# A change to a kernel

A Trainium2 kernel in raw Bass. Each change is traced through the code before it is run; then its result is given, and at the end why.

## The inputs

The reference program's inputs, by name, type and shape:

~~~text
L0_attn_x: float32 [4, 1024, 256]
L0_attn_w_qkv: float32 [768, 256]
L0_attn_w_proj: float32 [256, 256]
L0_attn_b_proj: float32 [256]
L0_attn_q_gamma: float32 [16]
L0_attn_q_beta: float32 [16]
L0_attn_k_gamma: float32 [16]
L0_attn_k_beta: float32 [16]
L0_ffn_w_gate: int32 [768, 256]
L0_ffn_w_up: int32 [768, 256]
L0_ffn_w_down: int32 [256, 768]
L1_attn_w_qkv: float32 [256, 768]
L1_attn_w_out: float32 [256, 256]
L1_attn_head_scales: float32 [8]
L1_ffn_norm_weight: float32 [256]
L1_ffn_router_weight: float32 [16, 256]
L1_ffn_router_bias: float32 [16]
L1_ffn_fc1_weight: float32 [12, 1024, 256]
L1_ffn_fc1_bias: float32 [12, 1024]
L1_ffn_fc2_weight: float32 [12, 256, 1024]
L1_ffn_fc2_bias: float32 [12, 256]
L1_ffn_constant_vectors: float32 [2, 256]
~~~

## The kernel

This version passes the check below. Parts that the changes do not touch are left out, as marked.

~~~python
from contextlib import ExitStack
import numpy as np
import concourse.bass as bass
from concourse import mybir
F32 = mybir.dt.float32
BF16 = mybir.dt.bfloat16
I32 = mybir.dt.int32
U32 = mybir.dt.uint32
ALU = mybir.AluOpType
ACT = mybir.ActivationFunctionType
AX = mybir.AxisListType
P = 128
BATCH, SEQ, DIM = 4, 1024, 256
# ... lines 14 to 18 left out
TPK = BLK // P
# ... lines 20 to 30 left out
QK_COLS = 2 * H0 * D0
# ... lines 32 to 40 left out
C_COLS = C_SPARE + TPK
# ... lines 42 to 63 left out
class Alloc:
    def __init__(self, nc, ctx, phase):
        self.nc, self.ctx, self.phase = nc, ctx, phase
        self.sems = []
        ctx.callback(self.clear)
    def sb(self, name, shape, dt=F32):
        return self.ctx.enter_context(self.nc.sbuf_tensor(f"{self.phase}_{name}", shape, dt))
    def ps(self, name, shape, dt=F32):
        return self.ctx.enter_context(self.nc.psum_tensor(f"{self.phase}_{name}", shape, dt))
# ... lines 73 to 80 left out
        self.nc, self.phase, self.end = nc, phase, nc.sbuf_usable_end // 32 * 32
    def sb(self, name, shape, dt=F32):
        self.end -= -(-int(np.prod(shape[1:])) * mybir.dt.size(dt) // 32) * 32
        return self.nc.alloc_sbuf_tensor_at(f"{self.phase}_{name}", shape, dt, offset=self.end)
def phase_qkv0(nc, d, keep, stacks):
    with ExitStack() as ctx:
# ... lines 87 to 107 left out
        vaug = a.sb("vaug", [P, 4, H0, VS0])
# ... lines 109 to 132 left out
        def _(sp):
            sp.dma_start(wT[:], d["L0_wqkvT"].rearrange("(c p) n -> p c n", p=P)).then_inc(w_in, 16)
            def load(b, h):
                if b > 0:
                    sp.wait_ge(v_ready, (b - 1) * TPB + (h + 1) * TPK)
                src = d["xT"][:, bass.ds(b * SEQ + h * BLK, BLK)].rearrange("(c p) n -> p c n", p=P)
                sp.dma_start(xT[:, h], src).then_inc(x_in[h], 16)
            def store(b, h, pieces=1):
                for k in range(pieces):
# ... lines 142 to 145 left out
                    src = parts[:, h].bitcast(F32).rearrange("p s k n -> p (s k) n")[:, :, at]
                    sp.dma_start(dst, src).then_inc(parts_out[h], 16)
# ... lines 148 to 168 left out
            for h in range(2):
                sp.wait_ge(parts_out[h], 16 * (BATCH + 1 + h))
        @block.gpsimd
        def _(pool):
            pool.memset(eps[:], QK0_EPS).then_inc(eps_set, 1)
            pool.memset(vaug[:], 0.0).then_inc(vaug_zero, 1)
            pool.wait_ge(vaug_zero, 1)
            pool.memset(vaug[:, :, :, D0:D0 + 1], 1.0).then_inc(vaug_set, 1)
# ... lines 177 to 194 left out
        def _(pe):
# ... lines 196 to 216 left out
            def turn(b, t):
# ... lines 218 to 247 left out
        def _(act):
# ... lines 249 to 255 left out
            def steps(b, lo, hi):
                for k in range(lo, hi):
# ... lines 258 to 273 left out
                    if k < TPB:
# ... lines 275 to 283 left out
                        act.dma_start(d["v0"][bass.ds(b * SEQ + k * P, P), :],
                                      vaug[:, k % 4].rearrange("p h c -> p (h c)")).then_inc(v_out[k % 4], 16)
# ... lines 286 to 289 left out
        def _(dve):
            half = D0 // 2
            dve.wait_ge(w_in, 16)
            for c in range(CD):
                last = dve.tensor_reduce(wmean[:, c], wT[:, c, 0:QK_COLS].rearrange("p (h c) -> p h c", c=D0),
                                         AX.X, ALU.add)
            last.then_inc(prep, 1)
# ... lines 297 to 299 left out
            for c in range(CD):
                w = wT[:, c, 0:QK_COLS].rearrange("p (h c) -> p h c", c=D0)
                last = dve.tensor_tensor(w, w, wmean[:, c].unsqueeze(2).to_broadcast([P, 2 * H0, D0]), ALU.subtract)
            last.then_inc(centred, 1)
# ... lines 304 to 307 left out
            for g in (gb, gbs):
                last = dve.tensor_scalar(g[:, 0:2], g[:, 0:2], float(D0) ** -0.5, None, ALU.mult)
            last.then_inc(prep, 1)
# ... lines 311 to 365 left out
class Shared:
# ... lines 367 to 370 left out
        def sb(name, kb, shape, dt=F32):
            return nc.alloc_sbuf_tensor_at("x_" + name, shape, dt, offset=top + kb * 1024)
# ... lines 373 to 388 left out
        self.v1 = [sb(f"v1{i}", 16 + 4 * i, [P, TPB, G1, VS1]) for i in range(2)]
# ... lines 390 to 395 left out
    def load_sums(self, sp, d, n):
        tok, i = slice(n * BLK, (n + 1) * BLK), n % 2
        sums = d["att0"].rearrange("g (j r) n -> (g j) r n", r=VS0)
        for c in range(CD):
            heads = slice(c * self.HEADS, (c + 1) * self.HEADS)
            sp.dma_start(self.sums[:, i, c], sums[heads, 0:D0, tok]).then_inc(self.sums_in[i], 16)
# ... lines 402 to 412 left out
class Stacks0:
# ... lines 414 to 426 left out
    def load(self, sp, d, b, hg, what="qkv"):
        tok = bass.ds(b * SEQ, SEQ)
        for name, stack, side, first_blk in (("q", self.q, 0, 0), ("k", self.k, 1, QK_BLK // 2)):
            if name not in what:
                continue
            for s, pair in enumerate(PAIRS1):
                rows = d["halves0"][pair[side] * QK_BLK + first_blk + hg // 2, (hg % 2) * 64:(hg % 2) * 64 + 64, tok]
                for r, heads in enumerate(rows.rearrange("(j r p) n -> r p j n", r=R0, p=D0)[r] for r in range(R0)):
                    at = r * ROWS0 + s * D0
                    sp.dma_start(stack[hg][at:at + D0].bitcast(F32), heads).then_inc(self.qk_in[hg], 16)
        if "v" in what:
            src = d["v0"][tok, hg * G0 * VS0:(hg + 1) * G0 * VS0].rearrange("(t p) c -> p t c", p=P)
            sp.dma_start(self.v[hg][:].rearrange("p t j c -> p t (j c)"), src).then_inc(self.v_in[hg], 16)
def phase_attention0(nc, d, keep, weights, stacks, shared):
    HALVES = SEQ // BLK
    ROUNDS = HALVES * TPB
    UNITS = ROUNDS * G0
# ... lines 444 to 446 left out
    STEPS = HALVES * HALF_STEPS
    GROUPS = BATCH * HG0
# ... lines 449 to 457 left out
    BUFS = HG0
# ... lines 459 to 485 left out
    def quarters_through(k):
        last = units_of(k)[-1] if k >= 0 else -1
# ... lines 488 to 491 left out
    def values_after(k):
        v, end, found = quarters_through(k - 1), quarters_through(k), []
# ... lines 494 to 498 left out
    def copied_after(half):
        end = UNITS // HALVES if half == 0 else 0
# ... lines 501 to 505 left out
    with ExitStack() as ctx:
# ... lines 507 to 520 left out
        PO = a.ps("PO", [P, BLK])
# ... lines 522 to 541 left out
        def _(sp):
# ... lines 543 to 550 left out
            def store(g, half):
                b, hg = g // HG0, g % HG0
                sp.wait_ge(out_copied, g * HALVES + half + 2)
                last = (g, half) == (GROUPS - 1, HALVES - 1)
                sp.dma_start(d["att0"][hg, :, b * SEQ + half * BLK:b * SEQ + (half + 1) * BLK], outT[:, half])\
                  .then_inc(shared.last_stored if last else out_stored[half], 16)
            stacks.load(sp, d, 0, 1)
            rows(0)
            for g in range(GROUPS):
# ... lines 560 to 564 left out
                if g > 0 and (g - 1) // HG0 + 1 < BATCH:
                    sp.wait_ge(pv_done, g * ROUNDS + RING // G0)
                    stacks.load(sp, d, (g - 1) // HG0 + 1, (g - 1) % HG0)
                if g == GROUPS - 2:
                    sp.wait_ge(shares_out, 16)
                    sp.wait_ge(pv_done, g * ROUNDS + RING // G0)
# ... lines 571 to 598 left out
        def _(pool):
# ... lines 600 to 602 left out
            for i in range(BUFS):
                for r in range(R0):
                    pool.dma_start(kst[i][r * ROWS0 + K:r * ROWS0 + KM].bitcast(F32),
                                   ones[:].to_broadcast([HALVES1, PAIRS0, SEQ])).then_inc(ones_set, 16)
            pool.memset(zero[:], 0.0).then_inc(zeroed, 1)
            pool.wait_ge(setup, 1)
            def cut_maxima(u):
# ... lines 610 to 615 left out
                pool.tensor_tensor(mhalves[:, half, :, 1], maxima[:, half], mhalves[:, half, :, 0], ALU.subtract).then_inc(m_cut, 1)
# ... lines 617 to 745 left out
        def _(act):
# ... lines 747 to 756 left out
            def copy_out(g, half):
                act.wait_ge(pv_done, g * ROUNDS + (half + 1) * TPB + RING // G0)
                act.wait_ge(out_stored[half], g * 16 + 16)
                act.activation(outT[:, half], PO[:], ACT.Copy).then_inc(out_copied, 1)
            def unit(g, s):
                act.wait_ge(scores, g * UNITS + s + 1)
                if s % G0 == 0:
                    act.wait_ge(pv_done, g * ROUNDS + s // G0 + 1)
# ... lines 765 to 777 left out
        def _(dve):
# ... lines 779 to 802 left out
            dve.wait_ge(weights.low, len(weights.shapes))
# ... lines 804 to 808 left out
            for c in range(CD):
                dve.wait_ge(shared.weighed, 2 + c)
                dve.tensor_tensor(att2T[:, 1, c], att[:, c], att2T[:, 0, c].bitcast(F32), ALU.subtract).then_inc(shared.weighed, 1)
# ... lines 812 to 815 left out
H1, D1 = 8, 32
G1 = 2
HG1 = H1 // G1
VS1 = 64
HPS = SEQ // BLK
# ... lines 821 to 831 left out
class Layer0Weights:
# ... lines 833 to 838 left out
    def raw_buffers(self, a):
# ... lines 840 to 844 left out
        self.w_in, self.scaled, self.geo_step, self.cut, self.low = (
            a.sem("w_" + n) for n in ("in", "scaled", "geo_step", "cut", "low"))
# ... lines 847 to 852 left out
    def fetch_scales(self, pool, d):
        row = d["L1_attn_head_scales"].rearrange("(o n) -> o n", o=1)
        pool.dma_start(self.hscale[:], row.to_broadcast([P, H1])).then_inc(self.w_in, 16)
    def prepare(self, pool, const, part):
# ... lines 857 to 862 left out
        if part == 1:
            dirs = const[:, C_DIRS:C_DIRS + 24].rearrange("p (h c) -> p h c", c=3)
            wq = [raw["qkv"][:, c, 0:DIM].rearrange("p (h c) -> p h c", c=D1) for c in range(CD)]
            for c in range(CD):
                last = pool.tensor_tensor(geo[:, c], wq[c][:, :, 0:3], dirs, ALU.mult)
            last.then_inc(self.geo_step, 1)
            pool.wait_ge(self.geo_step, 1)
            pool.tensor_tensor(dot[:], geo[:, :, :, 0], geo[:, :, :, 1], ALU.add)
            for c in range(CD):
                q = raw["qkv"][:, c, 0:DIM]
                last = pool.tensor_scalar(q, q, float(1.0 / np.sqrt(D1)), None, ALU.mult)
            last.then_inc(self.geo_step, 1)
# ... lines 875 to 880 left out
            for c in range(CD):
                last = pool.tensor_tensor(geo[:, c], dirs, dot[:, c].unsqueeze(2).to_broadcast([P, H1, 3]), ALU.mult)
            last.then_inc(self.geo_step, 1)
            pool.wait_ge(self.geo_step, 5)
            for c in range(CD):
                last = pool.tensor_tensor(wq[c][:, :, 0:3], wq[c][:, :, 0:3], geo[:, c], ALU.add)
            last.then_inc(self.geo_step, 1)
            pool.wait_ge(self.geo_step, 6)
        if part == 2:
            pool.wait_ge(self.scaled, len(self.WHOLE))
            for n in names:
                pool.tensor_copy(self.halves[n][:, 0], raw[n][:]).then_inc(self.cut, 1)
        for k, n in enumerate(names):
            if part == 3 + k // 2:
                pool.wait_ge(self.cut, k + 1)
# ... lines 896 to 899 left out
def phase_ffn0(nc, d, keep, weights, shared):
    with ExitStack() as ctx:
        a = Alloc(nc, ctx, "c")
        const = keep["const"]
        ident = const[:, C_IDENT:C_IDENT + P]
        bproj = shared.bproj
        wproj, wgate, wup, wdown, wqkv = (weights.halves[name] for name in ("proj", "gate", "up", "down", "qkv"))
        eps, warm = a.sb("eps", [P, 1]), a.sb("warm", [P, 1])
        sums, shares, xin, sums_in, xin_in = shared.sums, shared.shares, shared.xin, shared.sums_in, shared.xin_in
        LATE_TOKENS = slice((BATCH - 1) * SEQ, TOKENS)
        totals = a.sb("totals", [P, SEQ // shared.CUTS])
# ... lines 911 to 919 left out
        x2 = a.sb("x2", [P, 2, TPK, DIM])
        x2T = a.sb("x2T", [P, HALVES1, CD, BLK], F32R)
        stats = a.sb("stats", [P, 2, TPK, 6])
        moments = a.sb("moments", [P, 2, TPK, 2])
# ... lines 924 to 930 stand in the diff
        PO = [a.ps(f"PO{i}", [P, BLK]) for i in range(2)]
        QK = [PG[0], PG[1], PU[0], PU[1]]
        prep, vset = a.sem("prep"), a.sem("vset")
# ... lines 934 to 944 left out
        block = ctx.enter_context(nc.Block())
        @block.sync
        def _(sp):
            def step(b, h):
                if now := lagged(b, h, 0):
# ... lines 950 to 956 left out
                    if n == BLOCKS - HPS:
# ... lines 958 to 963 left out
                if (b, h) == (BATCH - 1, HPS):
                    for i in range(HPS):
                        sp.wait_ge(v_out[i], 16 + 16)
                    sp.wait_ge(halves_out, 16 * (1 + HPS))
                    sp.wait_ge(S["weighed"], BLOCKS)
                    load_keys1(sp, d, 0, shared.q1, shared.k1, shared.q1_in)
                    sp.wait_ge(S["summed1"], BLOCKS * TPK)
                    load_values1(sp, d, 0, shared.v1[0], shared.v1_in)
                if now := lagged(b, h, 2):
# ... lines 973 to 979 stand in the diff
                sp.wait_ge(S["lo_done"], BLOCKS * 4 + k + 1)
                sp.dma_start(d["qk1"].rearrange("(s k) p n -> k p s n", k=4)[k][:, :, TOKENS - BLK:TOKENS], halves[:, :, k])\
                  .then_inc(shared.ffn_stored, 16)
            for s in (x2_out, v_out):
                sp.wait_ge(s[0], 16 * BATCH + 16)
                sp.wait_ge(s[1], 16 * BATCH)
            sp.wait_ge(halves_out, 16 * BLOCKS)
        @block.gpsimd
        def _(pool):
            pool.memset(eps[:], LN_EPS).then_inc(prep, 1)
            for i in range(2):
                last = pool.memset(vaug[:, i], 0.0)
# ... lines 992 to 998 stand in the diff
                    n, i, new = now
                    pool.wait_ge(xin_in[i], b * 16 + 16)
                    pool.tensor_tensor(xin[:, i], xin[:, i], bproj[:].unsqueeze(1).to_broadcast([P, TPK, DIM]),
                                       ALU.add).then_inc(shared.biased, 1)
                if now := lagged(b, h, 1):
                    n, i, new = now
                    for k in range(HC):
                        pool.wait_ge(S["h_high"], n * HC + k + 1)
                        pool.tensor_tensor(hT[:, 1, k], hidden[:, k % 2], hT[:, 0, k].bitcast(F32), ALU.subtract)\
# ... lines 1008 to 1010 left out
        def _(pe):
            def turn(out, src, count):
                for c in range(CD):
                    for t in range(TPK):
                        mm = pe.transpose(out[c][:, t * P:(t + 1) * P], src[:, t, c * P:(c + 1) * P], ident)
# ... lines 1016 to 1097 left out
        def _(act):
# ... lines 1099 to 1106 left out
            def high_halves(n, xT, banks, name):
                for c in range(CD):
                    act.wait_ge(S[name + "_turned"], n * CD + c + 1)
                    act.activation(xT[:, 0, c], banks[c][:], ACT.Copy).then_inc(S[name + "_high"], 1)
            def step(b, h):
                gated = lagged(b, h, 1)
                for k in range(HC):
                    if k == 3 and (now := lagged(b, h, 2)):
                        high_halves(now[0], x2T, TR, "x2")
# ... lines 1116 to 1127 left out
                if now := lagged(b, h, 2):
                    n, i, new = now
                    act.wait_ge(v_out[i], stored(b, h, 2))
                    if n == 0:
# ... lines 1132 to 1138 stand in the diff
                    deviation(0, i, n, "aggr1", "std1")
                    high_halves(n, x1T, PG, "x1")
                if now := lagged(b, h, 1):
                    n, i, new = now
                    deviation(1, i, n, "aggr2", "std2")
                if now := lagged(b, h, 2):
# ... lines 1145 to 1152 stand in the diff
                        act.dma_start(d["qk1"][:, :, tok].rearrange("a p n -> p a n"),
                                      halves[:].rearrange("p s k n -> p (s k) n")).then_inc(halves_out, 16)
            block_pipeline(act, step, LAG)
        @block.vector
        def _(dve):
# ... lines 1158 to 1163 left out
            def moments_of(which, src, n, count, done):
                for t in range(TPK):
                    dve.wait_ge(S[count], n * TPK + t + 1)
                    dve.bn_stats(stats[:, which, t], src[:, t]).then_inc(S["stat" + done], 1)
# ... lines 1168 to 1171 left out
            def norm(which, src, out, n, done, x_done):
# ... lines 1173 to 1175 left out
                for t in range(TPK):
                    dve.tensor_scalar(out[:, t], src[:, t], moments[:, which, t, 0:1], rstd[:, which, t:t + 1],
                                      ALU.subtract, ALU.mult).then_inc(S[x_done], 1)
# ... lines 1179 to 1191 left out
            def step(b, h):
# ... lines 1193 to 1209 left out
                if now := lagged(b, h, 0):
                    n, i, new = now
                    dve.wait_ge(shared.biased, n + 1)
                    for t in range(TPK):
                        dve.wait_ge(S["projected"], n * TPK + t + 1)
                        dve.tensor_tensor(s1[:, t], xin[:, i, t], PO[t % 2][:, 0:DIM], ALU.add).then_inc(S["summed1"], 1)
                    moments_of(0, s1[:], n, "summed1", "1")
                if now := lagged(b, h, 2):
                    n, i, new = now
                    dve.wait_ge(halves_out, n * 16 + 16)
                    for k in range(4):
# ... lines 1221 to 1223 left out
                        dve.tensor_tensor(halves[:, 1, k], QK[k][:], halves[:, 0, k], ALU.subtract)\
# ... lines 1225 to 1229 left out
                for t in range(TPK):
                    if t == TPK // 2 and (other := lagged(b, h, 0)):
                        low_halves(other[0], x1T, [bank[:] for bank in PG], "x1")
                    if now:
                        n, i, new = now
                        dve.wait_ge(S["downed"], n * TPK + t + 1)
                        dve.tensor_tensor(s2[:, t], x1[:, i, t], PO[t % 2][:, 0:DIM], ALU.add).then_inc(S["summed2"], 1)
                if now:
                    moments_of(1, s2[:], now[0], "summed2", "2")
                if now := lagged(b, h, 1):
                    n, i, new = now
                    dve.wait_ge(x2_out[i], stored(b, h, 1))
                    norm(1, s2[:], x2[:, i], n, "2", "x2_done")
# ... lines 1243 to 1246 left out
def load_keys1(sp, d, g, q, k, arrived):
    hg, tok = g % HG1, slice(g // HG1 * SEQ, (g // HG1 + 1) * SEQ)
    for stack, side, first_blk in ((q, 0, 0), (k, 1, 2)):
# ... lines 1250 to 1259 stand in the diff
SLOTS = E * CAP
SUM_ROWS = TOKENS + CAP
NOWHERE = float(2 * SLOTS)
class Routed:
    def __init__(self, nc, ctx):
        a = Alloc(nc, ctx, "r")
# ... lines 1266 to 1272 left out
        sp.dma_start(self.x3[:, n * TPK:(n + 1) * TPK].rearrange("p t c -> p (t c)"),
                     d["sums1"][n * BLK:(n + 1) * BLK, :].rearrange("(p t) c -> p (t c)", p=P)).then_inc(self.sums_in[n], 16)
class Routing:
# ... lines 1276 to 1283 stand in the diff
    VARIANCE, ROOTS, DEVIATION = 18, 20, 21
    NORM = 22
    TURN = (24, 26)
# ... lines 1287 to 1301 stand in the diff
        a = Alloc(nc, ctx, "e")
        self.tokens, self.PM, self.max_taken, self.entry = tokens, PM, max_taken, entry
        self.iota = const[:, C_IOTA:C_IOTA + E]
        self.sums = [weights.w1[:, p].rearrange("p i (c n) -> p i c n", n=BLK) for p in range(2)]
        self.shares = [weights.w2[:, p].rearrange("p (i c h) n -> p i c (h n)", i=HPS, c=CD) for p in range(2)]
        self.x3T = self.shares
        self.x2 = a.sb("x2", [P, HPS, TPK, DIM])
        self.totals = a.sb("totals", [P, HPS, G1 * BLK // P])
# ... lines 1310 to 1315 left out
        self.before = a.sb("before", [P, P], BF16)
# ... lines 1317 to 1324 left out
        self.scaled, self.logits, self.below, self.expd, self.prob = (
            a.sb(n, [P, TPB, E]) for n in ("scaled", "logits", "below", "expd", "prob"))
# ... lines 1327 to 1336 left out
        self.sums_in = [a.sem(f"sums_in{i}") for i in range(HPS)]
        self.shares_in = [a.sem(f"shares_in{i}") for i in range(HPS)]
        self.x2_in = [a.sem(f"x2_in{i}") for i in range(HPS)]
        self.totals_in = [a.sem(f"totals_in{i}") for i in range(HPS)]
        self.totals_made = [a.sem(f"totals_made{i}") for i in range(HPS)]
        self.shares_out = [a.sem(f"shares_out{i}") for i in range(HPS)]
# ... lines 1343 to 1414 left out
    def send_sums(self, sp, outT, g, half):
        b, hg = g // HG1, g % HG1
        if g > 0:
            sp.wait_ge(self.shares_out[half], 16 * g)
        for j in range(G1):
            rows = slice(j * P // G1, (j + 1) * P // G1)
            sp.dma_start(self.totals[rows, half], outT[j * VS1 + D1:j * VS1 + D1 + 1, half]).then_inc(self.totals_in[half], 16)
        if b > 1:
            sp.wait_ge(self.projected, (b - 1) * HPS)
        for j in range(G1):
            to = (hg * G1 + j) * D1
            sp.dma_start(self.sums[b % 2][to % P:to % P + D1, half, to // P], outT[j * VS1:j * VS1 + D1, half])\
              .then_inc(self.sums_in[half], 16)
    def store_shares(self, sp, d, g, half):
        sp.wait_ge(self.totals_made[half], g + 1)
        b, hg = g // HG1, g % HG1
        heads, tok = slice(hg * G1, (hg + 1) * G1), slice(b * SEQ + half * BLK, b * SEQ + (half + 1) * BLK)
        sp.dma_start(d["shares1"][heads, tok].rearrange("h (c n) -> h c n", n=self.CUTS), self.totals[:, half])\
          .then_inc(self.shares_out[half], 16)
    def load_shares(self, sp, d, g, half):
        b, hg = g // HG1, g % HG1
# ... lines 1436 to 1438 left out
        heads, tok = slice(hg * G1, (hg + 1) * G1), slice(b * SEQ + half * BLK, b * SEQ + (half + 1) * BLK)
        share = d["shares1"][heads, tok].unsqueeze(1).to_broadcast([G1, D1, BLK])
        to = hg * G1 * D1
        sp.dma_start(self.shares[b % 2][to % P:to % P + G1 * D1, half, to // P], share).then_inc(self.shares_in[half], 16)
    def load_tokens(self, pool, d, b):
        if b > 0:
# ... lines 1445 to 1453 stand in the diff
            pe.matmul(spare[:, 0:P], ident, ident, start=True, stop=True)
    def multiply(self, pe, ident, spare, u, k):
        start, count = self.UNITS[u]
        b = start // TPB
        n = self.block_at(u, k, self.PROJECT)
        if n is not None:
            self.fill(pe, ident, spare, "project", n)
            out = self.bank("project", n)
# ... lines 1462 to 1464 left out
            self.free(pe, "project", n)
            for t in range(TPK):
                for c in range(CD):
                    mm = pe.matmul(out[:, t // 2, t % 2 * DIM:(t % 2 + 1) * DIM],
                                   self.sums[b % 2][:, n % HPS, c, t * P:(t + 1) * P],
# ... lines 1470 to 1472 left out
        if n is not None:
            self.fill(pe, ident, spare, "turn", n)
            out = self.bank("turn", n)
            pe.wait_ge(self.x3_done, (n + 1) * TPK)
            self.free(pe, "turn", n)
# ... lines 1478 to 1504 left out
    def activate(self, act, u, k):
# ... lines 1506 to 1520 left out
        if n is not None:
            act.wait_ge(self.x3_turned, n + 1)
            act.activation(self.x3T[b % 2][:, n % HPS], self.bank("turn", n)[:], ACT.Copy)\
               .then_inc(self.max_taken[self.entry["turn", n] % 2], 1)
# ... lines 1525 to 1530 left out
    def choose(self, dve, u, k):
# ... lines 1532 to 1539 left out
        for c in range(CD):
            n = self.block_at(u, k - c, self.WEIGH_LAST if u == len(self.UNITS) - 1 else self.WEIGH)
            if n is not None:
                i = n % HPS
                if c == 0:
                    dve.wait_ge(self.sums_in[i], self.SUM_DMAS * HG1 * (b + 1))
                    dve.wait_ge(self.shares_in[i], 16 * HG1 * (b + 1))
                sums = self.sums[b % 2][:, i, c]
                dve.tensor_tensor(sums, sums, self.shares[b % 2][:, i, c], ALU.mult).then_inc(self.weighed, 1)
        for i, first in enumerate(self.STATS[:len(self.blocks(u))]):
            if first <= k < first + 2:
# ... lines 1551 to 1553 left out
                for t in (2 * (k - first), 2 * (k - first) + 1):
                    dve.bn_stats(self.stats[:, n % HPS * TPK + t], self.x2[:, n % HPS, t]).then_inc(self.stat, 1)
        n = self.block_at(u, k, self.PROJECT)
        if n is not None:
            dve.wait_ge(self.x2_in[n % HPS], 16 * (b + 1))
            dve.wait_ge(self.projected, n + 1)
            x2 = self.x2[:, n % HPS].rearrange("p (k t) c -> p k (t c)", k=2)
            dve.tensor_tensor(x2, x2, self.bank("project", n)[:], ALU.add)\
               .then_inc(self.max_taken[self.entry["project", n] % 2], 1)
# ... lines 1563 to 1595 left out
        if part := self.part_at(u, k):
# ... lines 1597 to 1599 left out
            dve.tensor_tensor(self.scaled[:, these],
                              self.bank("logits", u, i)[:, 0, ts[0] * E:(ts[-1] + 1) * E].rearrange("p (t e) -> p t e", e=E),
                              self.rroots[:, 1, these].unsqueeze(2).to_broadcast([P, len(ts), E]), ALU.mult)\
               .then_inc(self.max_taken[self.entry["logits", u, i] % 2], 1)
        if k == self.CHOICE + 1:
# ... lines 1605 to 1609 left out
            dve.tensor_reduce(self.top[:, us], self.logits[:, us], AX.X, ALU.max).then_inc(step, 1)
        if k == self.CHOICE + 2:
            past(2)
            dve.tensor_tensor(self.below[:, us], self.logits[:, us], tiles(self.top[:, us]), ALU.subtract).then_inc(step, 1)
# ... lines 1614 to 1632 left out
        if k == self.CHOICE + 9:
            for t in range(lo + count // 2, lo + count):
                last = dve.max_index(self.besti[:, t], self.best[:, t], self.prob[:, t])
            last.then_inc(step, 1)
# ... lines 1637 to 1690 left out
    def prepare(self, pool, const):
# ... lines 1692 to 1694 left out
        for i in range(4):
            last = pool.memset(self.scan[i][:], 0.0)
        last.then_inc(self.prep, 1)
# ... lines 1698 to 1712 left out
FFN = 1024
FC = FFN // P
class ExpertWeights:
    def __init__(self, nc, ctx):
        a = Alloc(nc, ctx, "w")
        self.w1 = a.sb("w1", [P, 2, CD, FFN])
# ... lines 1719 to 1721 left out
        self.w1_in = [a.sem(f"w1_in{i}") for i in range(2)]
        self.w2_in = [a.sem(f"w2_in{i}") for i in range(2)]
    def load_up(self, eng, d, one, i):
        eng.dma_start(self.w1[:, i], d["L1_ffn_fc1T"][one].rearrange("o (c p) f -> p (o c) f", p=P))\
           .then_inc(self.w1_in[i], 16)
        eng.dma_start(self.b1[:, i], d["L1_ffn_fc1_biasT"][one].rearrange("o p c -> p (o c)")).then_inc(self.w1_in[i], 16)
    def load_down(self, eng, d, one, i):
        eng.dma_start(self.w2[:, i], d["L1_ffn_fc2T"][one].rearrange("o (c p) n -> p (o c) n", p=P))\
           .then_inc(self.w2_in[i], 16)
        eng.dma_start(self.b2[:, i], d["L1_ffn_fc2_bias"][one].to_broadcast([P, DIM])).then_inc(self.w2_in[i], 16)
def experts(nc, ctx, d, keep, weights, tokens, banks):
# ... lines 1733 to 1736 left out
    a, over = Alloc(nc, ctx, "f"), Overlay(nc, "f")
    ident = keep["const"][:, C_IDENT:C_IDENT + P]
    w1, w2, b1, b2 = weights.w1, weights.w2, weights.b1, weights.b2
# ... lines 1740 to 1754 left out
    w1_high, w1_low = (over.sb(f"w1_{half}", [P, CD, FFN], F32R) for half in ("high", "low"))
    x_in = [a.sem(f"x_in{i}") for i in range(2)]
    turned, x_high, x_low, w1_cut, w1_done, w2_cut, w2_done, h_ready, h_done, h_cut, h_left, y_ready, y_done = (
        a.sem(n) for n in ("turned", "x_high", "x_low", "w1_cut", "w1_done", "w2_cut", "w2_done", "h_ready", "h_done",
# ... lines 1759 to 1770 left out
    def is_first(s, i):
        return first(s) and i == 0
# ... lines 1773 to 1798 left out
    def tensor(pe):
        def turn(s, i):
# ... lines 1801 to 1808 left out
        def up(s, i):
            n = s * 2 + i
            pe.wait_ge(x_low, (n + 1) * CD)
            pe.wait_ge(w1_done, n + 1)
# ... lines 1813 to 1844 left out
        pe.wait_ge(w1_cut, 1)
# ... lines 1846 to 1878 left out
    def gpsimd(pool):
        pool.sem_inc(y_free, 2)
        def add(src, index):
            pool.indirect_dma_start(out=d["sums1"], out_offset=bass.IndirectOffsetOnAxis(ap=index.bitcast(U32), axis=0),
                                    in_=src, in_offset=None, bounds_check=SUM_ROWS - 1, oob_is_err=True,
# ... lines 1884 to 1890 left out
        pool.wait_ge(tokens.x3_out, 16 * (BLOCKS - HPS))
        pool.wait_ge(tokens.last_x3_out, 16 * HPS)
        for n in range(MLPS):
# ... lines 1894 to 1901 left out
                pool.sem_inc(pool_seen, 1)
                add(y[:, i, t], to[:, i, t:t + 1])
            pool.wait_ge(sent, 16 * ((n + 1) * (ST + 1) - (n == 0)))
# ... lines 1905 to 1910 stand in the diff
                dve.wait_ge(arrived, times)
                dve.tensor_copy(high, w).then_inc(cut, 1)
            def leave_low():
                dve.wait_ge(cut, n + 1)
                dve.tensor_tensor(low, w, high.bitcast(F32), ALU.subtract).then_inc(done, 1)
# ... lines 1916 to 1925 left out
        spare = keep["const"][:, C_SPARE:C_SPARE + ST]
        def numbers(n):
            return keep["const"][:, bass.ds(C_IOTA + E_MLP + n if isinstance(n, int) else dve.snap(n + (C_IOTA + E_MLP)), 1)]
# ... lines 1929 to 1936 left out
            dve.wait_ge(y_ready, n * ST + t + 1)
            dve.tensor_tensor(y[:, i, t], b2[:, i], PY[t % 2][:], ALU.add).then_inc(y_done, 1)
        def body(s, i):
# ... lines 1940 to 1951 stand in the diff
                    sums(n - 1, 1 - i, t)
            dve.wait_ge(y_free, n + 1)
            destinations(x[:, i], numbers(n), share[:], far[:], coef[:, i], to[:, i], name_step, n, to_ready)
            for f in range(FC):
                dve.wait_ge(h_cut, n * FC + f + 1)
                dve.tensor_tensor(h_low[:, f], h[:, f % 4], h_high[:, f].bitcast(F32), ALU.subtract)\
                   .then_inc(h_left, 1)
# ... lines 1959 to 1965 stand in the diff
    x3 = tokens.x3
    eps = over.sb("eps", [P, 1])
    warm = over.sb("warm", [P, 1])
    stats = over.sb("stats", [P, TILES, 6])
    moments = over.sb("moments", [P, TILES, 2])
    std = over.sb("std", [P, TILES])
    rstd = over.sb("rstd", [P, TILES])
    shift = over.sb("shift", [P, TILES])
# ... lines 1974 to 1976 left out
    def tiles(n):
        return slice(n * TPK, (n + 1) * TPK)
    def sync(sp):
        for n in range(BLOCKS):
            pieces = 2 if n == BLOCKS - 1 else 1
            for k in range(pieces):
                at = slice(k * TPK // pieces, (k + 1) * TPK // pieces)
# ... lines 1984 to 2001 left out
    def vector(dve):
        dve.memset(eps[:], LN_EPS).then_inc(prep, 1)
        def measure(n):
            dve.wait_ge(tokens.sums_in[n], 16)
# ... lines 2006 to 2022 left out
def phase_layer1(nc, d, keep, weights, tokens, shared):
    K = len(PAIRS1) * D1
    KM = K + HALVES1
    BUFS = HG1
    GROUPS = BATCH * HG1
    RING = 8
    SBANKS, MTILES = 3, 2
    STEP_LIST = [(qt, kh) for qt in range(TPB) for kh in range(qt // TPK + 1)]
    ROUND_LIST = [(half, kt) for half in range(HPS) for kt in range((half + 1) * TPK)]
    STEPS, ROUNDS = len(STEP_LIST), len(ROUND_LIST)
    UNITS = ROUNDS * G1
# ... lines 2034 to 2052 left out
        return sum(G1 for i in range(r + 1) if DIAGONAL[i])
# ... lines 2054 to 2056 left out
    TICKS = Routing.ORIGINS[-1] + Routing.SCATTER + Routing.BEHIND + 2 * TPK
# ... lines 2058 to 2063 left out
    for T in range(TICKS):
# ... lines 2065 to 2069 left out
    with ExitStack() as ctx:
        a = Alloc(nc, ctx, "d")
        const = keep["const"]
        ident = const[:, C_IDENT:C_IDENT + P]
        qst = [shared.q1] + [a.sb(f"qst{i}", [P, G1, SEQ], F32R) for i in range(1, BUFS)]
        kst = [shared.k1] + [a.sb(f"kst{i}", [P, G1, SEQ], F32R) for i in range(1, BUFS)]
        vst = shared.v1 + [a.sb(f"vst{i}", [P, TPB, G1, VS1]) for i in range(2, BUFS)]
        probs = a.sb("probs", [P, RING, BLK])
        outT = a.sb("outT", [P, HPS, BLK])
        mx = a.sb("mx", [P, G1, TPB, HPS])
# ... lines 2080 to 2086 left out
        PO = a.ps("PO", [P, BLK])
# ... lines 2088 to 2094 left out
            a.sem(n) for n in ("m_step", "m_cut", "m_turned", "m_copied", "rows_in"))
        scores, exped, masked, pv_done, out_copied = (
            a.sem(n) for n in ("scores", "exped", "masked", "pv_done", "out_copied"))
# ... lines 2098 to 2104 stand in the diff
            q0 = max(half * BLK, kt * P)
            return q0, (half + 1) * BLK - q0
        def keys(qt, kh):
            return min(BLK, (qt + 1) * P - kh * BLK)
        @block.sync
        def _(sp):
            def load(g):
                hg = g % BUFS
                load_keys1(sp, d, g, qst[hg], kst[hg], q_in[hg])
                load_values1(sp, d, g, vst[hg], v_in[hg])
# ... lines 2115 to 2119 left out
            def sums(g, half):
                sp.wait_ge(out_copied, g * HPS + half + 2)
                route.send_sums(sp, outT, g, half)
# ... lines 2123 to 2126 left out
            route.load_weights(sp, d)
            for g in range(GROUPS):
                if g > 0:
                    sums(g - 1, 1)
                    route.load_shares(sp, d, g - 1, 0)
                    route.store_shares(sp, d, g - 1, 1)
# ... lines 2133 to 2135 left out
                if g > 0:
                    route.load_shares(sp, d, g - 1, 1)
                if g + BUFS - 1 < GROUPS:
# ... lines 2139 to 2156 stand in the diff
            experts_sp(sp)
            combine_sp(sp)
        @block.tensor
        def _(pe):
# ... lines 2161 to 2179 left out
            def values(g, r):
# ... lines 2181 to 2188 left out
                if kt == 0:
                    pe.wait_ge(out_copied, g * HPS + half + 1)
# ... lines 2191 to 2274 left out
        def _(act):
# ... lines 2276 to 2280 left out
            def copy_out(g, half):
                act.wait_ge(pv_done, g * ROUNDS + HALF_ROUNDS[half] + RING // G1)
                if g > 0:
                    act.wait_ge(route.sums_in[half], g * route.SUM_DMAS)
                    act.wait_ge(route.totals_made[half], g)
                act.activation(outT[:, half], PO[:], ACT.Copy).then_inc(out_copied, 1)
            def unit(g, s):
                w = queries(*ROUND_LIST[s // G1])[1]
                act.wait_ge(scores, g * UNITS + s + 1)
                if s % G1 == 0:
                    act.wait_ge(pv_done, g * ROUNDS + s // G1 + 1)
# ... lines 2292 to 2312 left out
        def _(dve):
# ... lines 2314 to 2325 left out
            def minus_max(g):
# ... lines 2327 to 2335 left out
                dve.tensor_tensor(mhalves[:, 1], minus[:], mhalves[:, 0], ALU.subtract).then_inc(m_cut, 1)
# ... lines 2337 to 2341 left out
            for T in range(TICKS):
                if now := maximum_at(T):
                    take(*now)
                    if now[1] == STEPS - 1:
                        minus_max(now[0])
                g, i = T // ROUNDS, T % ROUNDS
                if g < GROUPS and i == (LATE_TOTALS[0] if g < GROUPS - 1 else 9):
# ... lines 2349 to 2354 stand in the diff
            combine_dve(dve)
def program(nc, d):
    d["shares0"] = nc.dram_tensor("shares0", [H0, TOKENS], F32).ap()
    d["sums1"] = nc.dram_tensor("sums1", [SUM_ROWS, DIM], F32).ap()
    d["shares1"] = nc.dram_tensor("shares1", [H1, TOKENS], F32).ap()
    d["halves0"] = nc.dram_tensor("halves0", [HALVES1 * QK_BLK, P, TOKENS], F32).ap()
    with ExitStack() as ctx:
        keep = {"const": ctx.enter_context(nc.sbuf_tensor("const", [P, C_COLS], F32))}
        shared = Shared(nc, ctx)
        with ExitStack() as layer0:
            weights = Layer0Weights(nc, layer0)
            with ExitStack() as attention:
                stacks = Stacks0(nc, attention, shared)
                phase_qkv0(nc, d, keep, stacks)
                phase_attention0(nc, d, keep, weights, stacks, shared)
            phase_ffn0(nc, d, keep, weights, shared)
        with ExitStack() as layer1:
            weights = ExpertWeights(nc, layer1)
            tokens = Routed(nc, layer1)
            phase_layer1(nc, d, keep, weights, tokens, shared)
# ... lines 2375 to 2418 left out
~~~

## The check

Each version is built for the chip and then run in the instruction-level simulator with its race detector on. The run must end, and the outputs must be finite and agree with the reference within bounds. A version can fail by a data race, a semaphore race, a deadlock, NaN or inf, wrong values, a read of memory that it has not written, or a refusal by the build. The simulator fills memory that was never written with NaN and refuses most reads of bytes that still belong to an earlier tile.

## Change 1, to the kernel above

~~~diff
--- before.py
+++ after.py
@@ -924,7 +924,7 @@
         std = a.sb("std", [P, 2, TPK])
         rstd = a.sb("rstd", [P, 2, TPK])
         halves = a.sb("halves", [P, HALVES1, 4, BLK])
-        vaug = a.sb("vaug", [P, 2, TPK, H1, VS1])
+        vaug = a.sb("vaug", [P, 2, HG1, TPK, G1, VS1])
         TR = [a.ps(f"TR{i}", [P, BLK]) for i in range(2)]
         PG = [a.ps(f"PG{i}", [P, BLK]) for i in range(2)]
         PU = [a.ps(f"PU{i}", [P, BLK]) for i in range(2)]
@@ -973,7 +973,7 @@
                     n, i, new = now
                     tok = slice(n * BLK, (n + 1) * BLK)
                     sp.wait_ge(S["x2_done"], (n + 1) * TPK)
-                    sp.dma_start(d["x2"][tok, :].rearrange("(t p) c -> p t c", p=P), x2[:, i])\
+                    sp.dma_start(d["x2"][tok, :].rearrange("(p t) c -> p (t c)", p=P), x2[:, i].rearrange("p t c -> p (t c)"))\
                       .then_inc(x2_out[i] if n < BLOCKS - 1 else shared.ffn_stored, 16)
             block_pipeline(sp, step, LAG)
             for k in range(4):
@@ -992,7 +992,7 @@
             last.then_inc(vset, 1)
             pool.wait_ge(vset, 1)
             for i in range(2):
-                last = pool.memset(vaug[:, i, :, :, D1:D1 + 1], 1.0)
+                last = pool.memset(vaug[:, i].rearrange("p g t j c -> p (g t j) c")[:, :, D1:D1 + 1], 1.0)
             last.then_inc(prep, 1)
             def step(b, h):
                 if (now := lagged(b, h, 0)) and not now[2]:
@@ -1132,7 +1132,8 @@
                         act.wait_ge(prep, PREP)
                     for t in range(TPK):
                         act.wait_ge(S["v_ready"], n * TPK + t + 1)
-                        act.activation(vaug[:, i, t, :, 0:D1], PO[t % 2][:, 0:DIM].rearrange("p (h c) -> p h c", h=H1),
+                        act.activation(vaug[:, i, :, t, :, 0:D1],
+                                       PO[t % 2][:, 0:DIM].rearrange("p (g j c) -> p g j c", g=HG1, j=G1),
                                        ACT.Copy).then_inc(S["v_copied"], 1)
                 if now := lagged(b, h, 0):
                     n, i, new = now
@@ -1145,8 +1146,8 @@
                     n, i, new = now
                     tok = slice(n * BLK, (n + 1) * BLK)
                     act.wait_ge(S["v_copied"], (n + 1) * TPK)
-                    act.dma_start(d["v1"][tok, :].rearrange("(t p) c -> p t c", p=P),
-                                  vaug[:, i].rearrange("p t h c -> p t (h c)"))\
+                    act.dma_start(values1(d, b)[:, :, i].rearrange("g p c -> p g c"),
+                                  vaug[:, i].rearrange("p g t j c -> p g (t j c)"))\
                        .then_inc(v_out[i] if n < BLOCKS - 1 else shared.ffn_stored, 16)
                     if n < BLOCKS - 1:
                         act.wait_ge(S["lo_done"], (n + 1) * 4 + 4)
@@ -1250,10 +1251,11 @@
         for s, pair in enumerate(PAIRS1):
             rows = d["qk1"][pair[side] * 4 + first_blk + hg // 2, (hg % 2) * 64:(hg % 2) * 64 + 64, tok]
             sp.dma_start(stack[s * D1:(s + 1) * D1].bitcast(F32), rows.rearrange("(j p) n -> p j n", p=D1)).then_inc(arrived, 16)
+def values1(d, b):
+    return d["v1"][b * SEQ:(b + 1) * SEQ, :].rearrange("(g p i) c -> g p i c", g=HG1, p=P)
 def load_values1(sp, d, g, v, arrived):
-    hg, tok = g % HG1, slice(g // HG1 * SEQ, (g // HG1 + 1) * SEQ)
-    src = d["v1"][tok, hg * G1 * VS1:(hg + 1) * G1 * VS1].rearrange("(t p) c -> p t c", p=P)
-    sp.dma_start(v[:].rearrange("p t j c -> p t (j c)"), src).then_inc(arrived, 16)
+    src = values1(d, g // HG1)[g % HG1]
+    sp.dma_start(v[:].rearrange("p t j c -> p (t j c)"), src.rearrange("p i c -> p (i c)")).then_inc(arrived, 16)
 E_COPY, E_CONST, E_MLP = 1, 2, 4
 MLPS = E - E_MLP
 TOP_K = 2
@@ -1276,8 +1278,8 @@
     UNITS = [(0, TPB), (TPB, TPB), (2 * TPB, TPB), (3 * TPB, TPK), (3 * TPB + TPK, TPK)]
     ORIGINS = [48, 96, 144, 185]
     STEPS = 20
-    TICKS = 62
-    WEIGH, WEIGH_LAST = (8, 12), (1,)
+    TICKS = 63
+    WEIGH, WEIGH_LAST = (7, 11), (1,)
     PROJECT = (10, 14)
     STATS = (11, 15)
     AGGR = (16, 17)
@@ -1287,15 +1289,15 @@
     SEND_COPY = 24
     LOGITS = (27, 28, 29, 30)
     CHOICE = LOGITS[-1]
-    EXPS, RANKS = 33, 42
-    SCATTER = 46
+    EXPS, RANKS = 33, 43
+    SCATTER = 47
     BEHIND = SCATTER - SEND_COPY
     LAST_PE = {11: (10,), 31: (24,), 32: (CHOICE,), RANKS + 1: (RANKS,)}
     LAST_ACT = {24: (20,), 25: (22,), 26: (23,), 33: (24,), EXPS + BEHIND: (EXPS,)}
-    LAST_DVE = {20: (1, 2), 23: (10, 11, 12, 16, 18, 19), 24: (21,)}
+    LAST_DVE = {12: (1, 2), 23: (10, 11, 12, 16, 18, 19), 24: (21,)}
     LAST_DVE.update(zip(range(SCATTER, SCATTER + BEHIND), zip(range(SEND_COPY, SCATTER))))
     LAST_POOL = dict(zip(range(SCATTER + BEHIND, SCATTER + BEHIND + 2 * TPK), zip(range(SCATTER, SCATTER + 2 * TPK))))
-    FILLS = {("project", 6): 26, ("project", 7): 24, ("logits", 3, 0): 5, ("turn", 7): 8, ("logits", 4, 0): 5}
+    FILLS = {("project", 6): 26, ("project", 7): 15, ("logits", 3, 0): 5, ("turn", 7): 8, ("logits", 4, 0): 5}
     LEAD = TPB // 2
     SCAN_AT = [LEAD, LEAD, LEAD, LEAD, 2 * LEAD + TPB]
     def __init__(self, nc, ctx, const, weights, tokens, PM, max_taken, entry):
@@ -1445,9 +1447,11 @@
             pool.wait_ge(self.x3_done, b * TPB)
         for i in range(HPS):
             tok = slice(b * SEQ + i * BLK, b * SEQ + (i + 1) * BLK)
-            pool.dma_start(self.x2[:, i], d["x2"][tok, :].rearrange("(t p) c -> p t c", p=P)).then_inc(self.x2_in[i], 16)
-    def wait_weights_free(self, sp, b):
+            pool.dma_start(self.x2[:, i].rearrange("p t c -> p (t c)"),
+                           d["x2"][tok, :].rearrange("(p t) c -> p (t c)", p=P)).then_inc(self.x2_in[i], 16)
+    def wait_sums_free(self, sp, b):
         sp.wait_ge(self.projected, (b + 1) * HPS)
+    def wait_shares_free(self, sp, b):
         sp.wait_ge(self.logits_ready, self.parts_through(b if b + 1 < BATCH else len(self.UNITS) - 1))
     def fill(self, pe, ident, spare, *name):
         for i in range(self.FILLS.get(name, 0)):
@@ -1905,6 +1909,11 @@
             pool.sem_inc(y_free, 1)
             if n == 0:
                 add_plain(0)
+    def cut_first(dve):
+        dve.wait_ge(weights.w1_in[0], 32)
+        dve.tensor_copy(w1_high[:], w1[:, 0]).then_inc(w1_cut, 1)
+        dve.wait_ge(w1_cut, 1)
+        dve.tensor_tensor(w1_low[:], w1[:, 0], w1_high[:].bitcast(F32), ALU.subtract).then_inc(w1_done, 1)
     def vector(dve):
         def cut_weights(w, high, low, arrived, times, cut, done, n):
             def take_high():
@@ -1940,12 +1949,12 @@
             n = s * 2 + i
             cuts = (cut_weights(w1[:, i], w1_high[:], w1_low[:], weights.w1_in[i], (s + 1) * 32, w1_cut, w1_done, n)
                     + cut_weights(w2[:, i], w2_high[:, i], w2_low[:, i], weights.w2_in[i], (s + 1) * 32, w2_cut, w2_done, n))
-            if is_first(s, i):
-                for cut in cuts:
-                    cut()
             for c in range(CD):
                 dve.wait_ge(x_high, n * CD + c + 1)
                 dve.tensor_tensor(xT[:, 1, c], TR[c][:], xT[:, 0, c].bitcast(F32), ALU.subtract).then_inc(x_low, 1)
+            if is_first(s, i):
+                for cut in cuts[2:]:
+                    cut()
             for t in range(ST):
                 if not is_first(s, i):
                     cuts[t]()
@@ -1959,7 +1968,7 @@
         over_experts(dve, body, plain_destinations)
         for t in range(ST):
             sums(MLPS - 1, (MLPS - 1) % 2, t)
-    return sync, tensor, scalar, gpsimd, vector, over.end
+    return sync, tensor, scalar, gpsimd, vector, cut_first, over.end
 def combine(nc, ctx, d, tokens, end):
     a, over = Alloc(nc, ctx, "g"), Overlay(nc, "g")
     over.end = end
@@ -2098,7 +2107,7 @@
         route = Routing(nc, ctx, const, weights, tokens, PM, max_taken, entry)
         banks = ([PM[0][:, c] for c in range(CD)], [PM[1][:, 0], PM[1][:, 1], PS[0][:], PS[1][:]],
                  [PS[2][:, 0:DIM], PO[:, 0:DIM]])
-        experts_sp, experts_pe, experts_act, experts_pool, experts_dve, end = experts(nc, ctx, d, keep, weights, tokens, banks)
+        experts_sp, experts_pe, experts_act, experts_pool, experts_dve, cut_first, end = experts(nc, ctx, d, keep, weights, tokens, banks)
         combine_sp, combine_act, combine_dve = combine(nc, ctx, d, tokens, end)
         block = ctx.enter_context(nc.Block())
         def queries(half, kt):
@@ -2139,18 +2148,22 @@
                     if g > 0:
                         sp.wait_ge(pv_done, g * ROUNDS + RING // G1)
                     load(g + BUFS - 1)
+                if g == GROUPS - 3:
+                    route.wait_sums_free(sp, BATCH - 2)
+                    weights.load_up(sp, d, bass.ds(0, 1), 0)
+                if g == GROUPS - 1:
+                    route.wait_shares_free(sp, BATCH - 2)
+                    weights.load_down(sp, d, bass.ds(0, 1), 0)
                 route.store_shares(sp, d, g, 0)
             route.load_shares(sp, d, GROUPS - 1, 0)
             sums(GROUPS - 1, 1)
             route.store_shares(sp, d, GROUPS - 1, 1)
             route.load_shares(sp, d, GROUPS - 1, 1)
-            route.wait_weights_free(sp, BATCH - 2)
-            weights.load_up(sp, d, bass.ds(0, 1), 0)
-            weights.load_down(sp, d, bass.ds(0, 1), 0)
             for n in range((BATCH - 1) * HPS, BLOCKS):
                 sp.wait_ge(route.x3_done, (n + 1) * TPK)
                 tokens.store(sp, d, n, tokens.last_x3_out)
-            route.wait_weights_free(sp, BATCH - 1)
+            route.wait_sums_free(sp, BATCH - 1)
+            route.wait_shares_free(sp, BATCH - 1)
             weights.load_up(sp, d, bass.ds(1, 1), 1)
             weights.load_down(sp, d, bass.ds(1, 1), 1)
             sp.wait_ge(route.scattered, 16 * TOP_K * TILES)
@@ -2349,6 +2362,8 @@
                     route.invert_totals(dve, g, 0)
                 if 0 < g <= GROUPS and i == (LATE_TOTALS[1] if g < GROUPS else 2):
                     route.invert_totals(dve, g - 1, 1)
+                if T == GROUPS * ROUNDS + 2:
+                    cut_first(dve)
                 for u, k in Routing.at(T, Routing.LAST_DVE):
                     route.choose(dve, u, k)
             experts_dve(dve)
~~~

### Trace

1. Hunks in the diff's order.
- `vaug` goes from [P,2,TPK,H1,VS1] to [P,2,HG1,TPK,G1,VS1].
- The `x2` store uses DRAM rows `(p t)`.
- The memset of ones uses a merged `(g t j)` view.
- The ScalarE copy of V out of `PO` goes by (g, j).
- The `v1` store goes to `values1(d, b)[:, :, i]`, and `load_values1` reads through `values1`.
- Routing constants change: TICKS, WEIGH, RANKS, SCATTER, LAST_DVE, FILLS.
- `load_tokens` uses `(p t)`.
- `wait_weights_free` is split in two.
- `cut_first` is added (w1_high, w1_low, w1_cut, w1_done), and `body` keeps `cuts[2:]` after the x_low loop.
- Expert 0's weight loads move to g = 13 and g = 15.
- `cut_first` is called at T = GROUPS*ROUNDS+2.

2. Sizes of `vaug`. HG1 = 4, TPK = 4, G1 = 2, VS1 = 64. Per slot that is 4*4*2*64 = 2048 elements, against 4*8*64 = 2048 before, so there is no growth. The memset view merges contiguous dims into 32 runs of 64 and sets column 32. The activation has out [128,4,2,32] and in [128,4,2,32], with three free dims. It reads fp32 from PSUM and writes SBUF, which ScalarE may do. Head h = g*2+j, and the input `(g j c)` matches.

3. `x2` round trip. The store puts tile element (p,t) at row n*512 + p*4 + t. `load_tokens` reads row p*4+t of the same block into (p,t). Both sides of the printed use agree, and both are contiguous 4 KiB rows. Other readers of d["x2"], if any, are in omitted lines.

4. Geometry of `values1`. A batch has 1024 rows of H1*VS1 = 512. `(g p i)` = 4*128*2 = 1024. One row holds (t j c) = 4*2*64 = 512. The load takes (i c) = 1024 elements per partition into [TPB=8,2,64], so tile index i*4+t. Source [128,1024] fits destination [128,1024]. The layout is right if i is the half of the batch and the batch index is the batch of the block.

5. Which batch does the store name? Old line: `d["v1"][tok, :]` with `tok = slice(n * BLK, (n + 1) * BLK)`, n coming from `now`. New line: `values1(d, b)[:, :, i]`. The enclosing condition is `if now := lagged(b, h, 2):`, then `n, i, new = now`. Nothing rebinds b, so b is the argument of `step(b, h)`. Is b the batch of n?

6. The body of `lagged` is left out, so its meaning comes from its uses. All stages use one `step(b, h)` with lags 0, 1 and 2. SyncE has the special step `(b, h) == (BATCH - 1, HPS)`, so h passes HPS-1 = 1 on the last batch, as a drain of the pipeline would need. Lag 0 uses `b * 16 + 16` for `xin_in`, which is right where n//2 = b. Lags 1 and 2 use `stored(b, h, 1)` and `stored(b, h, 2)`, a helper needed only if b is not n's own batch. The printed uses fit n = b*HPS + h - lag.

7. By hand, for lag 2 and HPS = 2:
- (0,0), (0,1): no block.
- (1,0), (1,1): n = 0, 1, true batch 0, written to `values1(d, 1)`.
- (2,0), (2,1): n = 2, 3, true batch 1, written to `values1(d, 2)`.
- (3,0), (3,1): n = 4, 5, true batch 2, written to `values1(d, 3)`.
- (3,2), (3,3): n = 6, 7, written to `values1(d, 3)` again.
Rows 0..1023 of d["v1"] then have no printed writer.

8. Could a per-batch drain save it, with h running to 3 for every b? Then lag 2 would give the right batch at h = 2, 3. That form would leave `stored` with nothing to do beyond `b*16+16`. It would also leave no overlap between batches, and the last batch would not need naming with HPS as the step after the last input. The printed lines favour step 7. The definition would settle it and is left out.

9. Consequence. At step (3,2) SyncE waits `v_out[i]` at 32 and runs `load_values1(sp, d, 0, shared.v1[0], ...)`, which reads `values1(d, 0)[0]`. The waits are met by the counts of stores, whose number did not change, so nothing hangs. The data are bytes never written, filled with NaN. The column of ones at D1 is missing as well, so the totals are bad too; a zero fill would give a zero total and an infinite reciprocal. PE multiplies these values in group 0.

10. Does the double write to `values1(d, 3)` race? n = 4 and n = 6 use i = 0. Before refilling `vaug[:, 0]`, ScalarE waits `v_out[i]` for the earlier store, and the second DMA follows on that queue. A full completion count means landed data, so this is ordered. The same holds for i = 1.

11. Early weight loads. `sums[0]` is w1[:,0]. ORIGINS[2] = 144 and PROJECT 14 give T = 158 in group 13. SyncE at g = 13 waits `projected` at 6, and batch 3 uses slot 1, so w1[:,0] is free. PE reaches T = 158 without SyncE's later work: group 13's keys were loaded at g = 10. For w2[:,0], logits of unit 2 end at T = 174, ahead of group 15 (T = 180). `logits_ready` covers the reads of `shares` and `x3T`. No cycle is seen.

12. WEIGH 7 in unit 3 is T = 192. It needs `totals_made[0]`, made at i = 9 of group 15, T = 189, which comes earlier on VectorE. LAST_DVE key 12 is T = 197, after `invert_totals(dve, 15, 1)` at T = 194. The move from 20 to 12 releases PE's wait at tick 11 sooner. BEHIND = 47-24 = 23, and step s runs at s+23 throughout. TICKS 63 = 47+16.

13. `cut_first` at T = 194 writes overlay memory. Just before it VectorE runs `invert_totals(dve, 15, 1)`. The totals it inverts come from `send_sums(15, 1)`, after `out_copied` 33 and so after the last `pv_done`. Its own wait line is omitted. PE's reads of the stacks would then be over. DMAs still reading `outT` for `sums` are not shown ordered with it; whether the overlay covers `outT` or routing buffers depends on omitted lines, so no finding. `w1_cut` and `w1_done` reach 1 each as before, since `cuts[2:]` leaves out the w1 pair. The w1_high to w1_low dependency is held by `dve.wait_ge(w1_cut, 1)`.

14. Weighing. The fault met first is the `v1` store under lag 2, which names the step's batch. Its load runs at SyncE's step (3,2), ahead of the changed parts of layer 1, and steps 9 and 10 found no hang or race in the stores before it, so no race or hang should precede it. Batch 0's V would be unwritten NaN at the first values matmul of layer 1. The overlay reuse in step 13 is only a possibility. The forecast is NaN, with the reservation that `lagged` and `block_pipeline` are not printed.

Verdict before the run: it produces NaN or inf (chance of passing: 30 in 100).

### Result

The version produced NaN or inf.

~~~text
NonfiniteError: v1 has 131072 nan elements, 100%
~~~

## Trying a fix

Steps 5, 7 and 9 hold. The message's 131072 is one group's `values1(d, 0)[0]`, 128 * 2 * 512 elements, and 100% means that neither half of batch 0 was stored. The store has to name `n // HPS`, the batch of its block, rather than the step's `b`.

~~~diff
--- before.py
+++ after.py
@@ -1147,5 +1147,5 @@
                     tok = slice(n * BLK, (n + 1) * BLK)
                     act.wait_ge(S["v_copied"], (n + 1) * TPK)
-                    act.dma_start(values1(d, b)[:, :, i].rearrange("g p c -> p g c"),
+                    act.dma_start(values1(d, n // HPS)[:, :, i].rearrange("g p c -> p g c"),
                                   vaug[:, i].rearrange("p g t j c -> p g (t j c)"))\
                        .then_inc(v_out[i] if n < BLOCKS - 1 else shared.ffn_stored, 16)
~~~

With `n // HPS`, blocks 0 and 1 fill both halves of batch 0 before `load_values1` reads it, and later blocks fill batches 1 to 3. The order `p g c` matches the walk over `vaug`. Counts, semaphores and space stay as they were. The left-out `lagged` likely gives `i` as `n % HPS`. The NaN may have hidden a fault in the early weight loads or in the overlay of `cut_first`, so a pass is likely but not sure. Chance of passing: 80 in 100.

The patched version passed the check.

The run confirms that batch 0's V rows were the missing ones and that the store has to follow its block. The patch cures the fault and gives up nothing of the change: no wait or order is added. That `i` is `n % HPS` was a guess at the left-out `lagged`, and the pass bears it out. The early weight loads and `cut_first` passed only as part of the whole, and the patched version was not run on a chip.

## Why change 1 failed

The deciding rule comes from the code: a lagged stage must address by its own block. Before the change the store did so, because its rows were `slice(n * BLK, (n + 1) * BLK)`, and `b` had no part in them.

A chip would be harmed too: the code gives batch 0 stale DRAM contents, batch 1 the V of batch 0 and batch 2 the V of batch 1. Batch 3 ends with its own V, since blocks 6 and 7 are stored there last. This was not run.

The trace in hindsight. The cause was reached before the run. Steps 5 to 7 decided it: `b` is never rebound, and the lag-2 steps start at (1,0). Those steps inferred `lagged` from `stored(b, h, 2)` and `(BATCH - 1, HPS)`. The failure of the first load and the pass of the one-line repair bear the inference out, against step 8's alternative.

Step 12 is false in "step s runs at s+23 throughout": `33: (24,)` runs step 24 nine later, and `RANKS + 1: (RANKS,)` runs step 43 one later.

Step 13 rested on left-out overlay lines. The patched version keeps `cut_first` and the early weight loads and passes, so those doubts are settled for the simulator's run only.

To carry over. When a store inside a lagged pipeline stage changes from addressing by block to addressing by batch, check that the batch index is that of the lagged block. Run by hand a step whose block belongs to the batch before the step's own: here (1, 0) for lag 2. With a lag of 1 the first step that has a block is (0, 1), where both batches are 0, so it would not show the fault.
